# Per-sample quantised residual, conditional linear layer and two low-rank adapters

A Trainium2 kernel in raw Bass, and a series of changes to it. Each change is traced through the code, then its result is given.

For each batch row the scalar and vector engines run `STEPS` quantiser slots, `G` per half of `xin`, and `add_y` leaves the sum in `x1`. The tensor engine multiplies `x1` by the row's own `w1b`, the vector engine adds the residual into `x2`, and `x2` is split into `x2h` and `x2l` for the second layer, whose weights the Pool engine splits into `w2h` and `w2l` during batch 0. Both adapters are folded once at the start into `e_dram` and `g_dram`; per row, `va` is loaded from `la`, `vg` from `g_dram`, and `ua` from `e_dram` and `a3`. The quantiser for batch b + 1 runs in the same slots as the matrix work of batch b, with tables such as `ACT_X2` and `DVE_V` naming the slot of each extra task. Counting semaphores order the five queues, and many setup tensors are views of buffers that the main loop later overwrites.

## The inputs

The reference program's inputs, by name, type and shape:

~~~text
x: float32 [8, 256, 1024]
condB_thresholds: float32 [8]
condB_deltas: float32 [8]
condB_zeropoints: float32 [8]
itok_B_3_7: int32 [8]
itok_B_0_2: int32 [8]
L1_cond_weight: float32 [8, 1024, 1024]
L2_cond_W: float32 [1024, 1024]
L2_cond_lora_A: float32 [5, 1024, 32]
L2_cond_lora_B_w: float32 [1024, 32]
L3_cond_A: float32 [8, 1024, 16]
L3_cond_B: float32 [8, 16, 1024]
~~~

## The kernel

This version passes the check below.

~~~python
import concourse.bass as bass
from concourse import mybir
from contextlib import ExitStack
def quantised_residual_adapter_stack(nc, x, params, w1, w2t, w2n, b3t, b2n, b2r, a3, la, ids_b, ids_a,
                                     own_rows, low_scale, ident, out, e_dram, g_dram):
    f32, f32r, bf16, i16 = mybir.dt.float32, mybir.dt.float32r, mybir.dt.bfloat16, mybir.dt.int16
    ALU = mybir.AluOpType
    ACT = mybir.ActivationFunctionType
    P = 128
    B, _, KT, T = x.shape
    OT = KT
    G = params.shape[2]
    NA = w1.shape[0]
    NL = la.shape[0]
    R2 = b2n.shape[2]
    R3 = a3.shape[0] // NA
    R = R2 + R3
    D = KT * P
    HALF = KT // 2
    CH = HALF * T
    TOP_LEVEL = 63.0
    MAGIC = 1.5 * 2.0 ** 23
    PAIRS = OT // 2
    OUT_BANKS = 2
    STEPS = 2 * G
    MASKS = STEPS - 2
    DUP = 64
    EH = NA * R2 // P
    LAST = B - 1
    TQ, MK = 4, 2
    ctx = ExitStack()
    with ctx:
        def sb(name, shape, dt=f32):
            return ctx.enter_context(nc.sbuf_tensor(name, shape, dt))
        def pb(name):
            return ctx.enter_context(nc.psum_tensor(name, [P, 512], f32))
        def sem(name):
            return ctx.enter_context(nc.semaphore(name))
        def chunk(t, c):
            return t[:, c * HALF:(c + 1) * HALF, :].rearrange("p k t -> p (k t)")
        xin = sb("xin", [P, KT, T])
        x1 = sb("x1", [P, KT, T])
        x2 = sb("x2", [P, 2, 2 * T])
        x2h = sb("x2h", [P, KT, T], f32r)
        x2l = sb("x2l", [P, KT, T], f32r)
        outb = sb("outb", [P, PAIRS, 2 * T])
        w1b = sb("w1b", [P, OT, KT * P])
        w2h = sb("w2h", [P, OT, KT * P], f32r)
        w2l = sb("w2l", [P, OT, KT * P], f32r)
        stage = sb("stage", [P, 2, KT * P])
        absx = sb("absx", [P, CH])
        tq = sb("tq", [P, TQ, CH])
        uq = sb("uq", [P, 2, CH])
        mask = sb("mask", [P, MK, CH], bf16)
        y = sb("y", [P, CH])
        par = sb("par", [P, 3, G])
        top = sb("top", [P, 8])
        negtop = sb("negtop", [P, 8])
        rdelta = sb("rdelta", [P, G])
        ylow = sb("ylow", [P, G])
        yhigh = sb("yhigh", [P, G])
        magic = sb("magic", [P, 1])
        top_spare = sb("top_spare", [P, 2])
        lscale = sb("lscale", [P, 1])
        ua = sb("ua", [P, D])
        uhh = sb("uhh", [P, D], f32r)
        ul0 = sb("ul0", [P, D], f32r)
        va = sb("va", [P, KT, R2])
        vg = sb("vg", [P, KT, R3])
        vh = sb("vh", [P, KT, P], f32r)
        vl = sb("vl", [P, KT, P], f32r)
        lowh = sb("lowh", [P, T], f32r)
        lows = sb("lows", [P, T], f32r)
        ycut = uq[:, 1, :]
        b3s = chunk(x1, 1).rearrange("p (k r) -> p k r", k=KT)
        a3s = outb[:, 0:2, :].rearrange("p j t -> p (j t)")
        b2s = outb[:, 2, 0:KT * R2].rearrange("p (k r) -> p k r", k=KT)
        rows = outb[:, 2, KT * R2:KT * R2 + NA]
        eye = outb[:, 3, 0:P]
        gsb = ua[:, :].rearrange("p (a k r) -> p a k r", a=NA, k=KT)
        b2rep = stage[:, 1, :]
        w2g = w1b
        dmask = va[:, :, :].rearrange("p k r -> p (k r)").rearrange("p (a r) -> p a r", a=NA)
        e_place = [x2[:, 0, :], x2[:, 1, :], outb[:, 0, :], outb[:, 1, :]]
        x2_bank = [pb(f"x2_bank{i}") for i in range(PAIRS)]
        out_bank = [pb(f"out_bank{i}") for i in range(OUT_BANKS)]
        low_bank = pb("low_bank")
        de_bank = pb("de_bank")
        e_bank = [x2_bank[PAIRS - 2], x2_bank[PAIRS - 1], low_bank, de_bank]
        par_in = sem("par_in")
        x_in = [sem(f"x_in{c}") for c in range(2)]
        w1_in = [sem(f"w1_in{j}") for j in range(OT // 2)]
        ua_zero = sem("ua_zero")
        b_in = sem("b_in")
        small_in = sem("small_in")
        w2g_in = [sem(f"w2g_in{j}") for j in range(KT // 2)]
        stage_in = [sem(f"stage_in{c}") for c in range(2)]
        u_in = sem("u_in")
        v_in = sem("v_in")
        store_done = [sem(f"store_done{c}") for c in range(2)]
        pads = sem("pads")
        par_step = sem("par_step")
        negtop_ready = sem("negtop_ready")
        abs_ready = sem("abs_ready")
        t_ready = sem("t_ready")
        mask_ready = sem("mask_ready")
        u_ready = sem("u_ready")
        clamped = sem("clamped")
        y_ready = sem("y_ready")
        y_cut = sem("y_cut")
        x1_ready = sem("x1_ready")
        pair_done = sem("pair_done")
        x2_ready = sem("x2_ready")
        out_ready = sem("out_ready")
        e_out = sem("e_out")
        diag_ready = sem("diag_ready")
        x2h_ready = sem("x2h_ready")
        x2l_ready = sem("x2l_ready")
        vh_ready = sem("vh_ready")
        vl_ready = sem("vl_ready")
        uh_ready = sem("uh_ready")
        ul_ready = sem("ul_ready")
        low_done = sem("low_done")
        lowh_ready = sem("lowh_ready")
        lows_ready = sem("lows_ready")
        d_done = sem("d_done")
        dmask_ready = sem("dmask_ready")
        g_tiles = sem("g_tiles")
        g_ready = sem("g_ready")
        e_done = sem("e_done")
        e_ready = sem("e_ready")
        w2h_ready = sem("w2h_ready")
        w2l_ready = sem("w2l_ready")
        block = ctx.enter_context(nc.Block())
        def group_of(s):
            return G - 1 - s % G
        def selections(b, s):
            return MASKS * b + s - s // G
        def x2_pairs(n):
            return PAIRS + n
        def out_pairs(n):
            return OUT_BANKS + n
        @block.sync
        def _(sp):
            def load_x(b, c):
                cut = slice(c * HALF, (c + 1) * HALF)
                sp.dma_start(xin[:, cut, :], x[bass.ds(b, 1), :, cut, :].rearrange("b p k t -> (b p) k t")) \
                    .then_inc(x_in[c], 16)
            def load_w1(a, j):
                sp.dma_start(w1b[:, 2 * j:2 * j + 2, :],
                             w1[bass.ds(a, 1), :, 2 * j:2 * j + 2, :].rearrange("a p j n -> (a p) j n")) \
                    .then_inc(w1_in[j], 16)
            def load_u(a):
                for r in (0, DUP):
                    sp.dma_start(ua[r:r + R2, :], e_dram[bass.ds(a, 1)].rearrange("a r n -> (a r) n")) \
                        .then_inc(u_in, 16)
                    sp.dma_start(ua[r + R2:r + R, :], a3[bass.ds(a * R3, R3), :]).then_inc(u_in, 16)
            def load_v(a, lab):
                sp.dma_start(va[:, :, :], la[bass.ds(lab, 1)].rearrange("a p k r -> (a p) k r")) \
                    .then_inc(v_in, 16)
                sp.dma_start(vg[:, :, :], g_dram[bass.ds(a, 1)].rearrange("a p k r -> (a p) k r")) \
                    .then_inc(v_in, 16)
            def ids_of(b):
                a = sp.value_load(ids_a[0:1, bass.ds(b, 1)], min_val=0, max_val=NA - 1)
                lab = sp.value_load(ids_b[0:1, bass.ds(b, 1)], min_val=0, max_val=NL - 1)
                return a, lab
            def store(b, c):
                sp.dma_start(out[bass.ds(b, 1), :, 2 * c:2 * c + 2, :].rearrange("b p j t -> (b p) j t"),
                             outb[:, 2 * c:2 * c + 2, :]).then_inc(store_done[c], 16)
            def load_w2g(i):
                sp.dma_start(w2g[:, i:i + 2, :], w2n[i:i + 2].rearrange("i p n -> p i n")).then_inc(w2g_in[i // 2], 16)
            sp.dma_start(par[:, :, :], params[:, :, :]).then_inc(par_in, 16)
            load_x(0, 0)
            for dst, src in ((b3s, b3t), (b2s, b2n), (eye, ident), (rows, own_rows)):
                sp.dma_start(dst, src).then_inc(b_in, 16)
            load_x(0, 1)
            load_w2g(0)
            for dst, src in ((lscale[:, :], low_scale), (a3s, a3), (b2rep, b2r)):
                sp.dma_start(dst, src).then_inc(small_in, 16)
            for i in range(2, KT, 2):
                load_w2g(i)
            a0, lab0 = ids_of(0)
            def store_e(e, done):
                h, n = divmod(e, 2)
                sp.wait_ge(e_ready, e + 1)
                sp.dma_start(e_dram.rearrange("(h a) r n -> h (a r) n", h=EH)[h, :, n * 512:(n + 1) * 512],
                             e_place[e]).then_inc(done, 16)
            def load_w2(i):
                sp.dma_start(stage[:, i % 2, :], w2t[i, :, :]).then_inc(stage_in[i % 2], 16)
            load_w2(0)
            for j in range(PAIRS):
                sp.wait_ge(g_tiles, 2 * (j + 1))
                load_w1(a0, j)
            sp.wait_ge(e_done, 2 * EH)
            load_w2(1)
            sp.wait_ge(x1_ready, 1)
            load_x(1, 0)
            sp.wait_ge(g_ready, 2)
            sp.dma_start(g_dram.rearrange("a p k r -> p a k r"), gsb[:, :, :, :]).then_inc(store_done[0], 16)
            for e in range(2 * EH - 1):
                store_e(e, e_out)
            store_e(2 * EH - 1, store_done[1])
            for i in range(2, OT):
                sp.wait_ge(w2l_ready, i - 1)
                load_w2(i)
                if i == 2:
                    sp.wait_ge(store_done[0], 16)
                    sp.wait_ge(store_done[1], 16)
                    sp.wait_ge(e_out, 16 * (2 * EH - 1))
                    load_v(a0, lab0)
                    sp.wait_ge(ua_zero, 1)
                    load_u(a0)
            sp.wait_ge(x1_ready, 2)
            load_x(1, 1)
            def next_batch(b, ahead):
                a, lab = ids_of(b + 1)
                for j in range(PAIRS):
                    sp.wait_ge(pair_done, 2 * PAIRS * b + j + 1)
                    load_w1(a, j)
                if ahead:
                    sp.wait_ge(x1_ready, 2 * (b + 1) + 1)
                    load_x(b + 2, 0)
                sp.wait_ge(vl_ready, 4 * (b + 1))
                sp.wait_ge(ul_ready, b + 1)
                load_v(a, lab)
                load_u(a)
                for c in range(2):
                    sp.wait_ge(out_ready, out_pairs(PAIRS * b + 2 * c + 2))
                    store(b, c)
                if ahead:
                    sp.wait_ge(x1_ready, 2 * (b + 1) + 2)
                    load_x(b + 2, 1)
            with sp.Fori(0, LAST - 1) as b:
                next_batch(b, True)
            next_batch(LAST - 1, False)
            for c in range(2):
                sp.wait_ge(out_ready, out_pairs(PAIRS * LAST + 2 * c + 2))
                store(LAST, c)
            for c in range(2):
                sp.wait_ge(store_done[c], 16 * (B + 1))
        @block.gpsimd
        def _(pool):
            nc.gpsimd.memset(vh[:, :, :].bitcast(f32), 0.0).then_inc(pads, 1)
            nc.gpsimd.memset(vl[:, :, :].bitcast(f32), 0.0).then_inc(pads, 1)
            nc.gpsimd.memset(ul0[:, :].bitcast(f32), 0.0).then_inc(pads, 1)
            pool.wait_ge(b_in, 64)
            for o in range(OT):
                pool.wait_ge(stage_in[o % 2], 16 * (o // 2 + 1))
                diag = stage[:, o % 2, o * P:(o + 1) * P]
                nc.gpsimd.tensor_tensor(diag, diag, eye, ALU.add).then_inc(diag_ready, 1)
                pool.wait_ge(diag_ready, o + 1)
                nc.gpsimd.tensor_copy(w2h[:, o, :], stage[:, o % 2, :]).then_inc(w2h_ready, 1)
                pool.wait_ge(w2h_ready, o + 1)
                nc.gpsimd.tensor_tensor(w2l[:, o, :], stage[:, o % 2, :], w2h[:, o, :].bitcast(f32),
                                        ALU.subtract).then_inc(w2l_ready, 1)
                if o == 0:
                    pool.wait_ge(store_done[0], 16)
                    nc.gpsimd.memset(ua[:, :], 0.0).then_inc(ua_zero, 1)
        D_AT, G_AT, E_AT = 6, (7, 11), (11, 12, 13, 13)
        FIRST, SECOND, LATER = range(3)
        ACT_V, DVE_V = (None, 2, 2), (2, 3, 3)
        ACT_U, DVE_U = (None, 4, 4), (8, 5, 5)
        ACT_X2, DVE_X2 = ((5, 6, 7, 8), (6, 7, 8, 9), (8, 9, 10, 11)), ((4, 5, 6, 7), (5, 6, 7, 8), (7, 8, 9, 10))
        ACT_LOW, DVE_LOW = (9, 10, 12), (9, 10, 12)
        ACT_OUT = ((11, 12, STEPS + 3, STEPS + 5), (12, 13, STEPS + 3, STEPS + 5), (14, 15, STEPS + 3, STEPS + 5))
        @block.scalar
        def _(act):
            def multiple(b, s, first=False):
                c, g = s // G, group_of(s)
                if s % G == 0:
                    act.wait_ge(x_in[c], 16 * (b + 1))
                if not (first and s < TQ):
                    act.wait_ge(clamped, STEPS * b + s - TQ + 1)
                nc.scalar.activation(tq[:, s % TQ, :], chunk(xin, c), ACT.Identity, bias=magic[:, 0:1],
                                     scale=rdelta[:, g:g + 1]).then_inc(t_ready, 1)
            def exceeds(b, s, first=False):
                c, g = s // G, group_of(s)
                if s % G == 1:
                    if not (first and c == 0):
                        act.wait_ge(y_cut, 2 * b + c)
                    nc.scalar.activation(absx[:, :], chunk(xin, c), ACT.Abs).then_inc(abs_ready, 1)
                    act.wait_ge(abs_ready, 2 * b + c + 1)
                if s % G:
                    if first and s == 1:
                        act.wait_ge(negtop_ready, 1)
                    if not (first and s <= MK):
                        act.wait_ge(y_ready, selections(b, s - MK))
                    nc.scalar.activation(mask[:, s % MK, :], absx[:, :], ACT.Relu,
                                         bias=negtop[:, g:g + 1], scale=1.0).then_inc(mask_ready, 1)
            def quantiser(b, s, first=False):
                multiple(b, s, first)
                if s >= 2:
                    exceeds(b, s - 2, first)
                elif not first:
                    exceeds(b - 1, s - 2 + STEPS)
            def round_x2(b, j):
                act.wait_ge(x2_ready, x2_pairs(PAIRS * b + j + 1))
                nc.scalar.activation(x2h[:, 2 * j:2 * j + 2, :].rearrange("p k t -> p (k t)"),
                                     x2[:, j % 2, :], ACT.Copy).then_inc(x2h_ready, 1)
            def round_v(b, first):
                act.wait_ge(v_in, 32 * (b + 1))
                if not first:
                    act.wait_ge(low_done, b)
                for c in (0, DUP):
                    nc.scalar.activation(vh[:, :, c:c + R2], va[:, :, :], ACT.Copy).then_inc(vh_ready, 1)
                    nc.scalar.activation(vh[:, :, c + R2:c + R], vg[:, :, :], ACT.Copy).then_inc(vh_ready, 1)
            def round_u(b, first):
                act.wait_ge(u_in, 64 * (b + 1))
                if not first:
                    act.wait_ge(pair_done, 2 * PAIRS * b)
                nc.scalar.activation(uhh[:, :], ua[:, :], ACT.Copy).then_inc(uh_ready, 1)
            def round_low(b):
                act.wait_ge(low_done, b + 1)
                nc.scalar.activation(lowh[:, :], low_bank[:, 0:T], ACT.Copy, scale=lscale[:, 0:1]) \
                    .then_inc(lowh_ready, 1)
                nc.scalar.activation(lows[0:DUP, :], low_bank[0:DUP, 0:T], ACT.Copy,
                                     scale=lscale[0:DUP, 0:1]).then_inc(lowh_ready, 1)
            def finish_out(b, j):
                if j % 2 == 0:
                    act.wait_ge(store_done[j // 2], 16 * (b + 1))
                act.wait_ge(pair_done, 2 * PAIRS * b + PAIRS + j + 1)
                nc.scalar.activation(outb[:, j, :], out_bank[j % OUT_BANKS][:, :], ACT.Copy) \
                    .then_inc(out_ready, 1)
            def adapters_part(s):
                if s == D_AT:
                    act.wait_ge(b_in, 64)
                    act.wait_ge(d_done, 1)
                    for a in range(NA):
                        nc.scalar.activation(dmask[:, a, :], de_bank[:, 0:R2], ACT.Copy,
                                             scale=rows[:, a:a + 1]).then_inc(dmask_ready, 1)
                for h in range(2):
                    if s == G_AT[h]:
                        act.wait_ge(g_tiles, HALF * (h + 1))
                        nc.scalar.activation(gsb[:, :, h * HALF:(h + 1) * HALF, :],
                                             out_bank[h][:, :].rearrange("p (i a r) -> p a i r", i=HALF, a=NA),
                                             ACT.Copy).then_inc(g_ready, 1)
                for e in range(2 * EH):
                    if s == E_AT[e]:
                        act.wait_ge(e_done, e + 1 if e < 2 else 2 * EH)
                        nc.scalar.activation(e_place[e], e_bank[e][:, :], ACT.Copy).then_inc(e_ready, 1)
            act.wait_ge(par_step, 1)
            nc.scalar.activation(negtop[:, :], top[:, :], ACT.Copy, scale=-1.0).then_inc(negtop_ready, 1)
            act.wait_ge(par_step, 6)
            for s in range(STEPS):
                quantiser(0, s, True)
                adapters_part(s)
            quantiser(1, 0)
            act.wait_ge(pads, 4)
            round_v(0, True)
            quantiser(1, 1)
            round_u(0, True)
            def batch(b, slots, kind=LATER, before=LATER):
                for s in range(2, STEPS + 2):
                    if s < 2 + slots:
                        quantiser(b + 1 + s // STEPS, s % STEPS)
                    elif slots:
                        exceeds(b + 1, s - 2)
                    if s == ACT_V[kind]:
                        round_v(b, False)
                    if s == ACT_U[kind]:
                        round_u(b, False)
                    for j in range(PAIRS):
                        if s == ACT_X2[kind][j]:
                            round_x2(b, j)
                    if s == ACT_LOW[kind]:
                        round_low(b)
                    for j in range(PAIRS):
                        if s == ACT_OUT[kind][j]:
                            finish_out(b, j)
                        elif kind != FIRST and s == ACT_OUT[before][j] - STEPS:
                            finish_out(b - 1, j)
            batch(0, STEPS, FIRST)
            batch(1, STEPS, SECOND, FIRST)
            with act.Fori(2, LAST - 1) as b:
                batch(b, STEPS)
            batch(LAST - 1, STEPS - 2)
            batch(LAST, 0)
            for j in range(PAIRS):
                if ACT_OUT[LATER][j] >= STEPS + 2:
                    finish_out(LAST, j)
        @block.vector
        def _(dve):
            def value(b, s):
                g = group_of(s)
                dve.wait_ge(t_ready, STEPS * b + s + 1)
                nc.vector.tensor_scalar(tq[:, s % TQ, :], tq[:, s % TQ, :], -MAGIC, par[:, 1, g:g + 1],
                                        ALU.add, ALU.mult).then_inc(u_ready, 1)
            def clamp(b, s, first=False):
                g = group_of(s)
                dve.wait_ge(u_ready, STEPS * b + s + 1)
                if s % G == 1 and not (first and s == 1):
                    dve.wait_ge(x1_ready, 2 * b + s // G)
                clamped_y = uq[:, s % 2, :] if s % G else y[:, :]
                nc.vector.tensor_scalar(clamped_y, tq[:, s % TQ, :], ylow[:, g:g + 1], yhigh[:, g:g + 1],
                                        ALU.max, ALU.min).then_inc(clamped, 1)
            def await_selection(b, s, first=False):
                if s % G:
                    dve.wait_ge(clamped, STEPS * b + s + 1)
                    dve.wait_ge(mask_ready, selections(b, s))
                    if not (first and s == 1):
                        dve.wait_ge(y_ready, selections(b, s - 1))
            def select(s):
                if s % G:
                    nc.vector.copy_predicated(y[:, :], mask[:, s % MK, :].bitcast(i16), uq[:, s % 2, :]) \
                        .then_inc(y_ready, 1)
            def cut_y(b, c):
                dve.wait_ge(y_ready, selections(b, G * (c + 1) - 1))
                nc.vector.scalar_tensor_tensor(ycut, absx[:, :], top[:, G - 1:G], y[:, :],
                                               ALU.is_gt, ALU.mult).then_inc(y_cut, 1)
            def add_y(b, c):
                dve.wait_ge(y_cut, 2 * b + c + 1)
                nc.vector.tensor_tensor(chunk(x1, c), chunk(xin, c), ycut, ALU.add).then_inc(x1_ready, 1)
            def quantiser(b, s, first=False, meanwhile=None):
                def back(n):
                    return (b, s - n) if s >= n else None if first else (b - 1, s - n + STEPS)
                to_clamp, to_select = back(1), back(2)
                ends_chunk = s % G == 1 and to_select is not None
                if ends_chunk and not meanwhile:
                    await_selection(*to_select, first)
                value(b, s)
                if ends_chunk and meanwhile:
                    await_selection(*to_select, first)
                    meanwhile()
                if to_select and not ends_chunk:
                    await_selection(*to_select, first)
                if to_clamp and not ends_chunk:
                    clamp(*to_clamp, first)
                    if meanwhile:
                        meanwhile()
                if to_select:
                    select(to_select[1])
                if ends_chunk:
                    chunk_before = (to_select[0], to_select[1] // G)
                    cut_y(*chunk_before)
                    dve.wait_ge(y_cut, 2 * chunk_before[0] + chunk_before[1] + 1)
                    clamp(*to_clamp)
                    add_y(*chunk_before)
            def flush(b):
                await_selection(b, STEPS - 2)
                clamp(b, STEPS - 1)
                select(STEPS - 2)
                await_selection(b, STEPS - 1)
                select(STEPS - 1)
                cut_y(b, 1)
                add_y(b, 1)
            def finish_x2(b, j):
                dve.wait_ge(pair_done, 2 * PAIRS * b + j + 1)
                if j >= 2:
                    dve.wait_ge(x2l_ready, PAIRS * b + j - 1)
                nc.vector.tensor_tensor(x2[:, j % 2, :], x2_bank[j][:, :],
                                        x1[:, 2 * j:2 * j + 2, :].rearrange("p k t -> p (k t)"), ALU.add) \
                    .then_inc(x2_ready, 1)
            def split_x2(b, j):
                dve.wait_ge(x2h_ready, PAIRS * b + j + 1)
                pair = slice(2 * j, 2 * j + 2)
                nc.vector.tensor_tensor(x2l[:, pair, :].rearrange("p k t -> p (k t)"), x2[:, j % 2, :],
                                        x2h[:, pair, :].rearrange("p k t -> p (k t)").bitcast(f32),
                                        ALU.subtract).then_inc(x2l_ready, 1)
            def split_v(b):
                dve.wait_ge(vh_ready, 4 * (b + 1))
                for c in (0, DUP):
                    for src, lo, hi in ((va, c, c + R2), (vg, c + R2, c + R)):
                        nc.vector.tensor_tensor(vl[:, :, lo:hi], src[:, :, :], vh[:, :, lo:hi].bitcast(f32),
                                                ALU.subtract).then_inc(vl_ready, 1)
            def split_u(b):
                dve.wait_ge(uh_ready, b + 1)
                nc.vector.tensor_tensor(ul0[0:DUP, :], ua[0:DUP, :], uhh[0:DUP, :].bitcast(f32),
                                        ALU.subtract).then_inc(ul_ready, 1)
            def split_low(b):
                dve.wait_ge(lowh_ready, 2 * (b + 1))
                nc.vector.scalar_tensor_tensor(lows[DUP:P, :], low_bank[DUP:P, 0:T], lscale[DUP:P, 0:1],
                                               lowh[DUP:P, :].bitcast(f32), ALU.mult, ALU.subtract) \
                    .then_inc(lows_ready, 1)
            nc.vector.memset(magic[:, :], MAGIC).then_inc(pads, 1)
            dve.wait_ge(par_in, 16)
            nc.vector.max(top[:, :], par[:, 0, :]).then_inc(par_step, 1)
            nc.vector.reciprocal(rdelta[:, :], par[:, 1, :]).then_inc(par_step, 1)
            nc.vector.tensor_scalar(ylow[:, :], par[:, 2, :], -1.0, None, ALU.mult).then_inc(par_step, 1)
            nc.vector.tensor_scalar(yhigh[:, :], par[:, 2, :], -1.0, TOP_LEVEL, ALU.mult, ALU.add) \
                .then_inc(par_step, 1)
            dve.wait_ge(par_step, 4)
            nc.vector.tensor_tensor(ylow[:, :], ylow[:, :], par[:, 1, :], ALU.mult).then_inc(par_step, 1)
            nc.vector.tensor_tensor(yhigh[:, :], yhigh[:, :], par[:, 1, :], ALU.mult).then_inc(par_step, 1)
            nc.vector.memset(top_spare[:, 0:1], 0.0).then_inc(x2_ready, PAIRS)
            nc.vector.memset(top_spare[:, 1:2], 0.0).then_inc(out_ready, OUT_BANKS)
            dve.wait_ge(par_step, 6)
            for s in range(STEPS):
                quantiser(0, s, True)
            quantiser(1, 0)
            def batch(b, steps, kind=LATER):
                for s in range(1, STEPS + 1):
                    if s == DVE_V[kind]:
                        split_v(b)
                    if s == DVE_U[kind]:
                        split_u(b)
                    if s == DVE_LOW[kind]:
                        split_low(b)
                    for j in range(PAIRS):
                        if s == DVE_X2[kind][j]:
                            finish_x2(b, j)
                    split = (lambda: split_x2(b, DVE_X2[kind].index(s))) if s in DVE_X2[kind] else None
                    if s < 1 + steps:
                        quantiser(b + 1 + s // STEPS, s % STEPS, meanwhile=split)
                    elif split:
                        split()
            batch(0, STEPS, FIRST)
            batch(1, STEPS, SECOND)
            with dve.Fori(2, LAST - 1) as b:
                batch(b, STEPS)
            batch(LAST - 1, STEPS - 1)
            flush(LAST)
            batch(LAST, 0)
        @block.tensor
        def _(pe):
            pe.wait_ge(b_in, 64)
            for k in range(KT):
                last = nc.tensor.matmul(de_bank[:, 0:R2], b3s[:, k, :], b2s[:, k, :],
                                        start=(k == 0), stop=(k == KT - 1))
            last.then_inc(d_done, 1)
            def adapters_e(e):
                per = P // R2
                h, n = divmod(e, 2)
                half = slice(n * 512, (n + 1) * 512)
                nc.tensor.matmul(e_bank[e][:, :], eye, b2rep[:, half], start=True, stop=False)
                nc.tensor.matmul(e_bank[e][:, :], dmask[:, h * per:(h + 1) * per, :].rearrange("p a r -> p (a r)"),
                                 a3s[:, half], start=False, stop=True).then_inc(e_done, 1)
            for i in range(KT):
                if i % 2 == 0:
                    pe.wait_ge(w2g_in[i // 2], 16)
                into = out_bank[i // HALF][:, (i % HALF) * P:(i % HALF + 1) * P]
                nc.tensor.matmul(into, eye, b3s[:, i, :], start=True, stop=False)
                for o in range(OT):
                    last = nc.tensor.matmul(into, w2g[:, i, o * P:(o + 1) * P], b3s[:, o, :],
                                            start=False, stop=(o == OT - 1))
                last.then_inc(g_tiles, 1)
            pe.wait_ge(dmask_ready, NA)
            pe.wait_ge(small_in, 48)
            for e in range(2 * EH):
                adapters_e(e)
            def product(b, o, tiles):
                into = out_bank[o // 2 % OUT_BANKS][:, (o % 2) * T:(o % 2 + 1) * T]
                for k in tiles:
                    cut = slice(k * P, (k + 1) * P)
                    for i, (w, xs) in enumerate(((w2h, x2h), (w2l, x2h), (w2h, x2l))):
                        nc.tensor.matmul(into, w[:, o, cut], xs[:, k, :], start=(o % 2 == 0 and k == 0 and i == 0),
                                         stop=False, skip_group_check=True)
            def v_x2(tiles):
                for k in tiles:
                    for i, (v, xs) in enumerate(((vh, x2h), (vl, x2h), (vh, x2l))):
                        last = nc.tensor.matmul(low_bank[:, 0:T], v[:, k, :], xs[:, k, :],
                                                start=(k == 0 and i == 0), stop=(k == KT - 1 and i == 2),
                                                skip_group_check=True)
                return last
            def u_low(j):
                for q in (2 * j, 2 * j + 1):
                    into = out_bank[j % OUT_BANKS][:, (q % 2) * T:(q % 2 + 1) * T]
                    cut = slice(q * P, (q + 1) * P)
                    nc.tensor.matmul(into, uhh[:, cut], lows[:, :], start=False, stop=False, skip_group_check=True)
                    last = nc.tensor.matmul(into, ul0[:, cut], lows[:, :], start=False, stop=True,
                                            skip_group_check=True)
                last.then_inc(pair_done, 1)
            def batch(b, w2_comes=False):
                for c in range(2):
                    pe.wait_ge(x1_ready, 2 * b + c + 1)
                    for o in range(OT):
                        j = o // 2
                        if c == 0 and o % 2 == 0:
                            pe.wait_ge(w1_in[j], 16 * (b + 1))
                            pe.wait_ge(x2_ready, PAIRS * b + j + 1)
                            if w2_comes and j >= PAIRS - 2:
                                pe.wait_ge(e_ready, j - (PAIRS - 2) + 1)
                        for k in range(c * HALF, (c + 1) * HALF):
                            last = nc.tensor.matmul(x2_bank[j][:, (o % 2) * T:(o % 2 + 1) * T],
                                                    w1b[:, o, k * P:(k + 1) * P], x1[:, k, :],
                                                    start=(o % 2 == 0 and k == 0), stop=(k == KT - 1),
                                                    skip_group_check=True)
                        if c == 1 and o % 2 == 1:
                            last.then_inc(pair_done, 1)
                early, late = range(KT - 2), range(KT - 2, KT)
                pe.wait_ge(vl_ready, 4 * (b + 1))
                pe.wait_ge(x2l_ready, PAIRS * (b + 1) - 1)
                v_x2(early)
                pe.wait_ge(out_ready, PAIRS * b + 1)
                for o in range(2):
                    if w2_comes:
                        pe.wait_ge(w2l_ready, o + 1)
                    product(b, o, early)
                pe.wait_ge(x2l_ready, PAIRS * (b + 1))
                v_x2(late).then_inc(low_done, 1)
                for o in range(OT):
                    if o % 2 == 0 and o:
                        pe.wait_ge(out_ready, PAIRS * b + o // 2 + 1)
                    if w2_comes and o >= 2:
                        pe.wait_ge(w2l_ready, o + 1)
                    product(b, o, range(KT) if o >= 2 else late)
                    if o == 2:
                        pe.wait_ge(lows_ready, b + 1)
                        pe.wait_ge(ul_ready, b + 1)
                        u_low(0)
                    elif o % 2 == 1 and o > 1:
                        u_low(o // 2)
            pe.wait_ge(g_ready, 2)
            batch(0, True)
            with pe.Fori(1, B) as b:
                batch(b)
def kernel(**inputs):
    import numpy as np
    import concourse.bacc as bacc
    from concourse.bass_utils import run_bass_kernel_spmd
    P = 128
    x = np.asarray(inputs["x"])
    B, T, D = x.shape
    KT = D // P
    w1 = np.asarray(inputs["L1_cond_weight"])
    w2 = np.asarray(inputs["L2_cond_W"])
    la = np.asarray(inputs["L2_cond_lora_A"])
    b2 = np.asarray(inputs["L2_cond_lora_B_w"])
    a3 = np.asarray(inputs["L3_cond_A"])
    b3 = np.asarray(inputs["L3_cond_B"])
    NA, NL, R2, R3 = w1.shape[0], la.shape[0], la.shape[2], a3.shape[2]
    params = np.stack([np.asarray(inputs[n]) for n in
                       ("condB_thresholds", "condB_deltas", "condB_zeropoints")])
    row = np.arange(P)
    arrays = {
        "x": x.reshape(B, T, KT, P).transpose(0, 3, 2, 1),
        "params": np.broadcast_to(params, (P,) + params.shape),
        "w1": w1.reshape(NA, KT, P, KT, P).transpose(0, 4, 1, 3, 2).reshape(NA, P, KT, D),
        "w2t": w2.reshape(KT, P, KT, P).transpose(0, 3, 2, 1).reshape(KT, P, D),
        "w2n": w2.reshape(KT, P, KT, P).transpose(2, 1, 0, 3).reshape(KT, P, D),
        "b3t": b3.reshape(NA * R3, KT, P).transpose(2, 1, 0),
        "b2n": b2.reshape(KT, P, R2).transpose(1, 0, 2),
        "b2r": np.tile(b2.T, (P // R2, 1)),
        "a3": a3.transpose(0, 2, 1).reshape(NA * R3, D),
        "la": la.reshape(NL, KT, P, R2).transpose(0, 2, 1, 3),
        "ids_b": np.asarray(inputs["itok_B_0_2"]).reshape(1, B),
        "ids_a": np.asarray(inputs["itok_B_3_7"]).reshape(1, B),
        "own_rows": (row[:, None] // R3 == np.arange(NA)).astype(np.float32),
        "ident": np.eye(P, dtype=np.float32),
        "low_scale": np.where(row % 64 < R2, 0.5, 1.0).astype(np.float32)[:, None],
    }
    arrays = {n: np.ascontiguousarray(a) for n, a in arrays.items()}
    nc = bacc.Bacc("TRN2", target_bir_lowering=False, num_devices=1)
    args = {n: nc.dram_tensor(n, a.shape, mybir.dt.from_np(a.dtype), kind="ExternalInput").ap()
            for n, a in arrays.items()}
    args["out"] = nc.dram_tensor("out", (B, P, KT // 2, 2 * T), mybir.dt.float32, kind="ExternalOutput").ap()
    args["e_dram"] = nc.dram_tensor("e_dram", (NA, R2, D), mybir.dt.float32, kind="Internal").ap()
    args["g_dram"] = nc.dram_tensor("g_dram", (NA, P, KT, R3), mybir.dt.float32, kind="Internal").ap()
    quantised_residual_adapter_stack(nc, **args)
    r = run_bass_kernel_spmd(nc, [arrays], core_ids=[0])
    got = np.asarray(r.results[0]["out"]).reshape(B, P, KT, T)
    return np.ascontiguousarray(got.transpose(0, 3, 2, 1).reshape(B, T, D))
~~~

## The check

Each version is built for the chip and then run in the instruction-level simulator with its race detector on. The run must end, and the outputs must be finite and agree with the reference within bounds. A version can fail by a data race (a PSUM bank conflict among them), a semaphore race, a deadlock, NaN or inf, wrong values, a read of memory that it has not written, or a refusal by the build. The simulator fills memory that was never written with NaN and refuses most reads of bytes that still belong to an earlier tile.

## Change 1, to the kernel above

~~~diff
--- before.py
+++ after.py
@@ -233,11 +233,11 @@
             with sp.Fori(0, LAST - 1) as b:
                 next_batch(b, True)
             next_batch(LAST - 1, False)
+            for j in range(PAIRS):
+                sp.wait_ge(out_ready, out_pairs(PAIRS * LAST + j + 1))
+                sp.dma_start(out[LAST, :, j, :], outb[:, j, :]).then_inc(store_done[j // 2], 16)
             for c in range(2):
-                sp.wait_ge(out_ready, out_pairs(PAIRS * LAST + 2 * c + 2))
-                store(LAST, c)
-            for c in range(2):
-                sp.wait_ge(store_done[c], 16 * (B + 1))
+                sp.wait_ge(store_done[c], 16 * (B + 2))
         @block.gpsimd
         def _(pool):
             nc.gpsimd.memset(vh[:, :, :].bitcast(f32), 0.0).then_inc(pads, 1)
~~~

The last batch is stored by one DMA per output pair, each behind its own `out_ready` wait, and the closing waits on `store_done` ask for `16 * (B + 2)`. Two things are to be checked: whether `16 * (B + 2)` equals all that each `store_done[c]` receives, and whether `out_ready` reaches `out_pairs(PAIRS * LAST + j + 1)` only after `finish_out(LAST, j)` has written `outb[:, j, :]`.

Each `store_done[c]` takes 16 from one setup store: the `g_dram` store for c = 0 and `store_e(2 * EH - 1, store_done[1])` for c = 1. `next_batch` runs for b = 0 to `LAST - 1`, so `store(b, c)` adds 16 * (B - 1). The new loop sends pairs 0 and 1 to `store_done[0]` and pairs 2 and 3 to `store_done[1]`, 32 each. The sum is 16 + 16 * (B - 1) + 32 = `16 * (B + 2)`, so the closing waits can be met, and only by every store.

`out_ready` starts at `OUT_BANKS` = 2 from the `top_spare` memset, and each `finish_out` adds 1. The scalar engine calls them in pair order: pairs 0 and 1 late in their own batch, pairs 2 and 3 in slots 3 and 5 of the next one, or in the closing loop for `LAST`. The Trainium skill's page "PSUM — Partial Sum Buffer" states that ScalarE's queue is strict FIFO. Before `finish_out(LAST, j)` completes the count is therefore no more than 2 + `PAIRS * LAST` + j, one short of the wait, so each DMA reads a finished `outb[:, j, :]`.

Verdict: it passes the check.

Result: the version passed the check.

## Change 2, to the kernel above

This one passes the check and is taken as given; a later change starts from it.

~~~diff
--- before.py
+++ after.py
@@ -576,28 +576,30 @@
                                                     skip_group_check=True)
                         if c == 1 and o % 2 == 1:
                             last.then_inc(pair_done, 1)
-                early, late = range(KT - 2), range(KT - 2, KT)
                 pe.wait_ge(vl_ready, 4 * (b + 1))
-                pe.wait_ge(x2l_ready, PAIRS * (b + 1) - 1)
-                v_x2(early)
-                pe.wait_ge(out_ready, PAIRS * b + 1)
-                for o in range(2):
+                for pairs in (range(PAIRS - 2), range(PAIRS - 2, PAIRS - 1), range(PAIRS - 1, PAIRS)):
+                    tiles = range(2 * pairs[0], 2 * pairs[-1] + 2)
+                    pe.wait_ge(x2l_ready, PAIRS * b + pairs[-1] + 1)
+                    v_part = v_x2(tiles)
+                    if pairs[0] == 0:
+                        pe.wait_ge(out_ready, PAIRS * b + 1)
+                    for o in range(2):
+                        if w2_comes:
+                            pe.wait_ge(w2l_ready, o + 1)
+                        product(b, o, tiles)
+                    if pairs[-1] == PAIRS - 1:
+                        v_part.then_inc(low_done, 1)
+                for o in range(2, OT):
+                    if o % 2 == 0:
+                        pe.wait_ge(out_ready, PAIRS * b + o // 2 + 1)
                     if w2_comes:
                         pe.wait_ge(w2l_ready, o + 1)
-                    product(b, o, early)
-                pe.wait_ge(x2l_ready, PAIRS * (b + 1))
-                v_x2(late).then_inc(low_done, 1)
-                for o in range(OT):
-                    if o % 2 == 0 and o:
-                        pe.wait_ge(out_ready, PAIRS * b + o // 2 + 1)
-                    if w2_comes and o >= 2:
-                        pe.wait_ge(w2l_ready, o + 1)
-                    product(b, o, range(KT) if o >= 2 else late)
+                    product(b, o, range(KT))
                     if o == 2:
                         pe.wait_ge(lows_ready, b + 1)
                         pe.wait_ge(ul_ready, b + 1)
                         u_low(0)
-                    elif o % 2 == 1 and o > 1:
+                    elif o % 2 == 1:
                         u_low(o // 2)
             pe.wait_ge(g_ready, 2)
             batch(0, True)
~~~

## Change 3, on top of change 1

~~~diff
--- before.py
+++ after.py
@@ -345,10 +345,8 @@
                 quantiser(0, s, True)
                 adapters_part(s)
             quantiser(1, 0)
+            quantiser(1, 1)
             act.wait_ge(pads, 4)
-            round_v(0, True)
-            quantiser(1, 1)
-            round_u(0, True)
             def batch(b, slots, kind=LATER, before=LATER):
                 for s in range(2, STEPS + 2):
                     if s < 2 + slots:
~~~

The scalar engine's calls `round_v(0, True)` and `round_u(0, True)` before `batch` are removed, and `quantiser(1, 1)` now precedes the `pads` wait. Two things are to be checked: whether `vh_ready` and `uh_ready` reach the counts that `split_v(0)` and `split_u(0)` wait for, and whether everything `quantiser(1, 1)` reads is ready without the `pads` wait in front of it.

`round_v` raises `vh_ready` by 4 per call and `round_u` raises `uh_ready` by 1. `ACT_V` and `ACT_U` hold `None` for `FIRST`, so `batch(0, STEPS, FIRST)` calls neither, and the next call is `round_v(1, False)` in `batch(1, STEPS, SECOND, FIRST)`. The vector engine enters `split_v(0)` in slot 2 and waits for `vh_ready` at 4, with the count at 0. Its clamps have then run through `clamp(1, 0)`, so `clamped` is `STEPS` + 1. The scalar engine goes on until `multiple(1, 5)` in slot 5, which waits for `STEPS + 5 - TQ + 1` = `STEPS` + 2. That increment belongs to `clamp(1, 1)`, behind `split_v(0)`. Each engine waits for the other. `split_u(0)` has the same lack on `uh_ready`, but it stands in slot 8 and is not reached.

`quantiser(1, 1)` reads `xin`, `absx`, `rdelta`, `magic` and `negtop`, the same buffers as the slots before it, and `par_step` at 6 stands ahead of all of them. The `pads` wait it now precedes counts the memsets of `vh`, `vl` and `ul0`, which it does not read, and that of `magic`, which stands ahead of the `par_step` instructions on the vector queue, so this place holds.

The tensor engine meanwhile stops at `vl_ready`, and the kernel cannot end.

Verdict: it deadlocks.

Result: the version deadlocked.

~~~text
DeadlockException: Deadlock detected!
simulate(): machine quiescent with 19 timeline(s) still parked — deadlock:
  core 0 I-1213: parked on SemWait { wait: SyncWait { sync_type: semaphore, id: 138, ant_name: Some("vh_ready"), wait_mode: sem_ge_imm, wait_value: Some(4), wait_reg: None }, receive_overhead_ns: 7 }
  core 0 I-1214: parked on DeviceAcquire { device: Engine { engine: DVE, component: WAIT_STAGE }, role: OTHER, parts: DeviceParts { mask: 65535, mode: 0 } }
  core 0 I-1215: parked on DeviceAcquire { device: Engine { engine: DVE, component: WAIT_STAGE }, role: OTHER, parts: DeviceParts { mask: 65535, mode: 0 } }
  core 0 I-1216: parked on DeviceAcquire { device: Engine { engine: DVE, component: WAIT_STAGE }, role: OTHER, parts: DeviceParts { mask: 65535, mode: 0 } }
[cut]
~~~

## Change 4, on top of change 2

This one passes the check and is taken as given; later changes start from it.

~~~diff
--- before.py
+++ after.py
@@ -191,16 +191,19 @@
             for j in range(PAIRS):
                 sp.wait_ge(g_tiles, 2 * (j + 1))
                 load_w1(a0, j)
+            sp.wait_ge(g_ready, 2)
+            sp.dma_start(g_dram.rearrange("a p k r -> p a k r"), gsb[:, :, :, :]).then_inc(store_done[0], 16)
+            sp.wait_ge(x1_ready, 1)
+            load_x(1, 0)
             sp.wait_ge(e_done, 2 * EH)
             load_w2(1)
-            sp.wait_ge(x1_ready, 1)
-            load_x(1, 0)
-            sp.wait_ge(g_ready, 2)
-            sp.dma_start(g_dram.rearrange("a p k r -> p a k r"), gsb[:, :, :, :]).then_inc(store_done[0], 16)
             for e in range(2 * EH - 1):
                 store_e(e, e_out)
             store_e(2 * EH - 1, store_done[1])
             for i in range(2, OT):
+                if i == OT // 2:
+                    sp.wait_ge(x1_ready, 2)
+                    load_x(1, 1)
                 sp.wait_ge(w2l_ready, i - 1)
                 load_w2(i)
                 if i == 2:
@@ -210,8 +213,6 @@
                     load_v(a0, lab0)
                     sp.wait_ge(ua_zero, 1)
                     load_u(a0)
-            sp.wait_ge(x1_ready, 2)
-            load_x(1, 1)
             def next_batch(b, ahead):
                 a, lab = ids_of(b + 1)
                 for j in range(PAIRS):
@@ -233,11 +234,11 @@
             with sp.Fori(0, LAST - 1) as b:
                 next_batch(b, True)
             next_batch(LAST - 1, False)
+            for j in range(PAIRS):
+                sp.wait_ge(out_ready, out_pairs(PAIRS * LAST + j + 1))
+                sp.dma_start(out[LAST, :, j, :], outb[:, j, :]).then_inc(store_done[j // 2], 16)
             for c in range(2):
-                sp.wait_ge(out_ready, out_pairs(PAIRS * LAST + 2 * c + 2))
-                store(LAST, c)
-            for c in range(2):
-                sp.wait_ge(store_done[c], 16 * (B + 1))
+                sp.wait_ge(store_done[c], 16 * (B + 2))
         @block.gpsimd
         def _(pool):
             nc.gpsimd.memset(vh[:, :, :].bitcast(f32), 0.0).then_inc(pads, 1)
@@ -249,17 +250,18 @@
                 diag = stage[:, o % 2, o * P:(o + 1) * P]
                 nc.gpsimd.tensor_tensor(diag, diag, eye, ALU.add).then_inc(diag_ready, 1)
                 pool.wait_ge(diag_ready, o + 1)
-                nc.gpsimd.tensor_copy(w2h[:, o, :], stage[:, o % 2, :]).then_inc(w2h_ready, 1)
+                nc.gpsimd.tensor_scalar(w2h[:, o, :], stage[:, o % 2, :], 1.0, None, ALU.mult) \
+                    .then_inc(w2h_ready, 1)
                 pool.wait_ge(w2h_ready, o + 1)
                 nc.gpsimd.tensor_tensor(w2l[:, o, :], stage[:, o % 2, :], w2h[:, o, :].bitcast(f32),
                                         ALU.subtract).then_inc(w2l_ready, 1)
                 if o == 0:
                     pool.wait_ge(store_done[0], 16)
                     nc.gpsimd.memset(ua[:, :], 0.0).then_inc(ua_zero, 1)
-        D_AT, G_AT, E_AT = 6, (7, 11), (11, 12, 13, 13)
+        D_AT, G_AT, E_AT = 9, (10, 12), (12, 13, 14, 14)
         FIRST, SECOND, LATER = range(3)
-        ACT_V, DVE_V = (None, 2, 2), (2, 3, 3)
-        ACT_U, DVE_U = (None, 4, 4), (8, 5, 5)
+        ACT_V, DVE_V = (2, 2, 2), (3, 3, 3)
+        ACT_U, DVE_U = (4, 4, 4), (8, 5, 5)
         ACT_X2, DVE_X2 = ((5, 6, 7, 8), (6, 7, 8, 9), (8, 9, 10, 11)), ((4, 5, 6, 7), (5, 6, 7, 8), (7, 8, 9, 10))
         ACT_LOW, DVE_LOW = (9, 10, 12), (9, 10, 12)
         ACT_OUT = ((11, 12, STEPS + 3, STEPS + 5), (12, 13, STEPS + 3, STEPS + 5), (14, 15, STEPS + 3, STEPS + 5))
@@ -345,10 +347,8 @@
                 quantiser(0, s, True)
                 adapters_part(s)
             quantiser(1, 0)
+            quantiser(1, 1)
             act.wait_ge(pads, 4)
-            round_v(0, True)
-            quantiser(1, 1)
-            round_u(0, True)
             def batch(b, slots, kind=LATER, before=LATER):
                 for s in range(2, STEPS + 2):
                     if s < 2 + slots:
@@ -356,9 +356,9 @@
                     elif slots:
                         exceeds(b + 1, s - 2)
                     if s == ACT_V[kind]:
-                        round_v(b, False)
+                        round_v(b, kind == FIRST)
                     if s == ACT_U[kind]:
-                        round_u(b, False)
+                        round_u(b, kind == FIRST)
                     for j in range(PAIRS):
                         if s == ACT_X2[kind][j]:
                             round_x2(b, j)
~~~

## Change 5, on top of change 4

~~~diff
--- before.py
+++ after.py
@@ -213,6 +213,8 @@
                     load_v(a0, lab0)
                     sp.wait_ge(ua_zero, 1)
                     load_u(a0)
+            sp.wait_ge(x1_ready, 2)
+            load_x(1, 1)
             def next_batch(b, ahead):
                 a, lab = ids_of(b + 1)
                 for j in range(PAIRS):
~~~

After the loop of `load_w2` calls, the sync queue gains a wait for `x1_ready` at 2 and a `load_x(1, 1)`. Two things are to be checked: whether each multiple of 16 on `x_in[1]` that `multiple` waits for stands for its own batch's rows, and whether no load writes the second half of `xin` while `multiple`, `exceeds` or `add_y` still reads it.

`x_in[1]` takes 16 per load into the second half of `xin`. `load_x(0, 1)` makes 16, `load_x(1, 1)` at `i == OT // 2` makes 32, and the added `load_x(1, 1)` makes 48. `multiple(2, G)` waits for `16 * (b + 1)` = 48, which now stands for a second copy of batch 1's rows instead of `load_x(2, 1)`. From batch 2 on the count waited for is one load short.

`multiple(1, G)`, in `batch(0, STEPS, FIRST)`, waits for `x_in[1]` at 32, which the first copy alone supplies, and then reads `chunk(xin, 1)`. The added DMA has `x1_ready` at 2 in front of it, already met at `i == OT // 2`, and before that the loop's last `w2l_ready` wait, at 6. These say that batch 0 is finished with the half and that Pool has split six tiles; they do not cover batch 1's reads by the scalar engine. The DMA therefore rewrites the half with no order against `multiple(1, G)`.

This comes in batch 1, before the short count is used in batch 2. The added load copies the same rows of `x` as the first, so this overlap puts no other values in the half, while the short count could let batch 2 read the wrong rows.

Verdict: it fails with a data race.

Result: the version failed with a data race.

~~~text
RaceCondition: Single-core race (core 0)
WRITE(xin) without proper synchronization with prior op READ(xin) which is Activation instruction #70, but this WRITE is only synchronized with Activation instructions through #49. The current op is SDMA packets on HWDGE queue of SP (qSPDynamicHW) engines 0,1,2,3,4,5,6,7,8,9,10,11,12,13,14,15 (#39 on engine 0).
Prior Instruction I-587 : ACT Activation wait:S[clamped]>=21 out=[dt.float32@tq_set:[[4096, 128], [1, 1024]]] in=[dt.float32@xin_set+1024:[[2048, 128], [1, 1024]], dt.float32@magic_set:[[1, 128], [1, 1]], dt.float32@rdelta_set+7:[[8, 128], [1, 1]], 0] func=ActivationFunctionType.Identity  update:S[t_ready]++1
[cut]
~~~
